# A change to a kernel

A Trainium2 kernel in raw Bass. Each change is traced through the code before it is run; then its result is given, and at the end why.

## The inputs

The reference program's inputs, by name, type and shape:

~~~text
L0_attn_x: float32 [4, 512, 1024]
L0_ffn_W_base: float32 [1024, 1024]
L0_ffn_b_base: float32 [1024]
L0_ffn_W_gate: float32 [8, 1024]
L0_ffn_A: float32 [8, 16, 1024]
L0_ffn_B: float32 [8, 1024, 16]
L1_attn_wq_a: float32 [256, 1024]
L1_attn_q_a_ln_w: float32 [256]
L1_attn_wq_b: float32 [4096, 256]
L1_attn_wkv_a: float32 [128, 1024]
L1_attn_kv_a_ln_w: float32 [64]
L1_attn_wkv_b: float32 [6144, 64]
L1_attn_wo: float32 [1024, 4096]
L1_ffn_W: float32 [1024, 1024]
L1_ffn_b: float32 [1024]
L1_ffn_A: float32 [8, 16, 1024]
L1_ffn_B: float32 [8, 1024, 16]
L1_ffn_router_W: float32 [8, 1024]
L1_ffn_router_b: float32 [8]
~~~

## The kernel

This version passes the check below. Parts that the changes do not touch are left out, as marked.

~~~python
import math
from contextlib import ExitStack
import numpy as np
import concourse.bass as bass
from concourse import mybir
F = mybir.dt.float32
R = mybir.dt.float32r
H16 = mybir.dt.float16
BF = mybir.dt.bfloat16
U32 = mybir.dt.uint32
ALU = mybir.AluOpType
ACT = mybir.ActivationFunctionType
AX = mybir.AxisListType
NT = 16
D = 1024
KD = 8
# ... lines 17 to 21 left out
C_ID, C_COS, C_SIN, C_MEAN, C_MASK, C_SEL, C_IOTA, C_N = 0, 128, 384, 640, 1152, 1280, 1288, 1296
# ... lines 23 to 25 left out
class Queue:
    def __init__(self, sem):
        self.sem, self.ops, self.key = sem, [], 0
    def put(self, fn, toks, tok=None):
# ... lines 30 to 33 left out
    def do(self, fn, *toks):
        return self.put(fn, toks, Token(self.sem))
    def run(self, fn, *toks):
        self.put(fn, toks)
    def dma(self, out, in_, slot, *toks):
        slot.n += 16
        self.put(lambda e, s=slot.sem: e.dma_start(out, in_).then_inc(s, 16), toks)
        return Token(slot.sem, slot.n)
# ... lines 42 to 44 left out
        for _, _, _, tok in self.ops:
# ... lines 46 to 48 left out
    def issue(self, e):
        seen = {}
        def wait(toks):
            for tok in toks:
                if isinstance(tok, (list, tuple)):
                    wait(tok)
                elif tok is not None and seen.get(id(tok.sem), 0) < tok.val:
                    seen[id(tok.sem)] = tok.val
                    e.wait_ge(tok.sem, tok.val)
        for _, toks, fn, tok in self.ops:
# ... lines 59 to 68 left out
class Phase:
    def __init__(self, nc, name):
        self.nc, self.name, self.ctx, self.k = nc, name, ExitStack(), 0
        self.pe, self.act, self.dve, self.pool, self.sp = [
            Queue(self.ctx.enter_context(nc.semaphore(f"{name}_{e}"))) for e in ("pe", "act", "dve", "pool", "sp")]
    def sb(self, name, shape, dt=F):
        return self.ctx.enter_context(self.nc.sbuf_tensor(f"{self.name}_{name}", shape, dt))
    def bank(self, name, dt=F):
        n = 512 if dt == F else 1024
        return self.ctx.enter_context(self.nc.psum_tensor(f"{self.name}_{name}", [128, n], dt))
    def slot(self):
        self.k += 1
        return Slot(self.ctx.enter_context(self.nc.semaphore(f"{self.name}_s{self.k}")))
# ... lines 82 to 91 left out
class Ring:
    def __init__(self, bufs):
        self.bufs, self.i, self.free = bufs, -1, [[] for _ in bufs]
    def next(self):
        self.i = (self.i + 1) % len(self.bufs)
        return self.i, self.bufs[self.i], self.free[self.i]
# ... lines 98 to 100 left out
def mm3(q, out, a, b, start, stop, *toks, sig=False, **kw):
    mm(q, out, a[0], b[0], start, False, *toks, **kw)
    mm(q, out, a[0], b[1], False, False, **kw)
    return mm(q, out, a[1], b[0], False, stop, sig=sig, **kw)
def f(ap):
    return ap.bitcast(F)
class Norm:
    def __init__(self, ph, n, half):
        self.ph, self.half = ph, half
        self.st = Ring([ph.sb(f"st{i}", [128, 2, 6]) for i in range(n)])
        self.mv = Ring([ph.sb(f"mv{i}", [128, 4]) for i in range(n)])
    def stats(self, x, *toks):
        ph = self.ph
        _, st, _ = self.st.next()
        i, mv, free = self.mv.next()
# ... lines 116 to 118 left out
        t = ph.pool.do(lambda e: e.tensor_scalar(mv[:, 2:3], mv[:, 1:2], 1e-5, None, ALU.add), t)
        t = ph.pool.do(lambda e: e.tensor_tensor(mv[:, 3:4], mv[:, 2:3], self.half, ALU.pow), t)
# ... lines 121 to 126 left out
        self.mv.free[i] = [t]
        return t
    def apply(self, h, x, s, *toks):
        i, mv, t = s
        t = self.ph.dve.do(lambda e: e.tensor_scalar(h, x, mv[:, 0:1], mv[:, 3:4], ALU.subtract, ALU.mult), t, *toks)
        self.mv.free[i] = [t]
        return t
def layers(nc, a, out):
    root = ExitStack()
    with root:
        def sb(name, shape, dt=F):
# ... lines 138 to 144 stand in the diff
        maskb = sb("maskb", [128, 128], BF)
        half = sb("half", [128, 1])
        ident = cst[:, C_ID:C_ID + 128]
        xb = sb("xb", [128, NT, D])
        g = dict(nc=nc, a=a, out=out, wbd=wbd, mwd=mwd, otd=otd, cst=cst, vec=vec, identb=identb, maskb=maskb,
                 half=half[:, 0:1], ident=ident, xb=xb)
        first(**g)
        lora_layer(0, **g)
        with ExitStack() as mid:
            def m(name, shape, dt=F):
# ... lines 155 to 160 stand in the diff
        out_projection(**g)
        lora_layer(1, **g)
def first(nc, a, wbd, mwd, cst, vec, identb, maskb, half, ident, xb, **_):
    ph = Phase(nc, "A")
    pe, act, dve, pool, sp = ph.pe, ph.act, ph.dve, ph.pool, ph.sp
    s_c = ph.slot()
    sp.dma(cst[:, :], a["cst"], s_c)
    t_cst = sp.dma(vec[:, :], a["vec"], s_c)
    t_half = pool.do(lambda e: e.memset(half, -0.5))
    act.do(lambda e: e.activation(identb[:, :], ident, ACT.Copy), t_cst)
    act.do(lambda e: e.activation(maskb[:, :], cst[:, C_MASK:C_MASK + 128], ACT.Copy))
    hT = ph.sb("hT", [128, KD, 2048])
    xs = [ph.slot() for _ in range(4)]
    hb = Ring([ph.sb(f"h{i}", [128, D]) for i in range(2)])
    tr = Ring([ph.bank(f"tr{i}") for i in range(2)])
    ob = Ring([ph.bank(f"ob{i}") for i in range(2)])
    mb_ = [ph.bank(f"m{i}") for i in range(2)]
    wb_ = [ph.bank(f"w{i}") for i in range(2)]
    norm = Norm(ph, 3, half)
    t_x = []
    for i in range(4):
        t_x.append(sp.dma(xb[:, 4 * i:4 * i + 4, :], a["x"][512 * i:512 * i + 512, :].rearrange("(t p) d -> p t d", p=128), xs[i]))
# ... lines 183 to 185 left out
    s_g, s_v = ph.slot(), ph.slot()
    t_wv = sp.dma(wv[:, :, :], a["wv"], s_v)
# ... lines 188 to 192 left out
    free = dict(wqn=[], mb=[[], []], wb=[[], []])
# ... lines 194 to 198 left out
    def load_wo(kt):
        i, w, fr = wo.next()
        loaded[kt] = (i, w, sp.dma(w[:, :, :], a["wo"][256 * kt:256 * kt + 256, :].rearrange("(h j) d -> j h d", j=128), s_wo[i], fr))
    def absorbed(G):
        t_in = loaded["g"]
        done = []
# ... lines 205 to 210 left out
        for k in range(2):
            n, o, fr = bst.next()
# ... lines 213 to 219 left out
        for hf in range(2):
# ... lines 221 to 227 left out
        wo.free[i] = [t]
# ... lines 229 to 236 left out
    def apply(t):
        i, h, fr = hb.next()
# ... lines 239 to 242 left out
    for t in range(NT):
# ... lines 244 to 248 left out
        for q in range(2):
            b, ps, fb = tr.next()
            for k in range(4):
                tt = mm(pe, ps[:, 128 * k:128 * k + 128], h[:, 128 * (4 * q + k):128 * (4 * q + k) + 128], ident, True, True,
                        ta, fb, t_cst, sig=(k == 3), is_transpose=True)
            dst = hT[:, 4 * q:4 * q + 4, 128 * t:128 * t + 128]
# ... lines 255 to 258 left out
        hb.free[i] = [tt]
# ... lines 260 to 266 left out
    junk.free = [[hb.free[0]]]
# ... lines 268 to 270 left out
    acr.free = [[], [hb.free[1]]]
    SC = 1.0 / (512.0 ** 0.5)
    xv = xb[:, :, :].rearrange("p (n c) d -> p n c d", n=4)
    def scores(j, n, m, toks):
# ... lines 275 to 278 left out
        else:
            i, jk, fr = junk.next()
# ... lines 281 to 319 left out
        b, ps, fb = ob.next()
# ... lines 321 to 326 left out
        dst = xv[:, :, c, 128 * j:128 * j + 128]
        src = ps[:, :].rearrange("p (n c) -> p n c", n=4)
        ob.free[b] = [dve.do(lambda e, d=dst, s=src: e.tensor_tensor(d, s, d, ALU.add), t)]
# ... lines 330 to 336 left out
        toks = []
# ... lines 338 to 344 left out
    kt = 3
    for j in range(KD):
        toks = []
# ... lines 348 to 361 left out
    sp.wait([s.all() for s in s_bst + s_mst])
    ph.end()
def lora_layer(L, nc, a, out, cst, vec, half, ident, xb, **_):
    ph = Phase(nc, f"F{L}")
    pe, act, dve, pool, sp = ph.pe, ph.act, ph.dve, ph.pool, ph.sp
    WT = [ph.sb("wh", [128, KD, W0N], R), ph.sb("wl", [128, KD, W0N], R)]
    BT = [ph.sb("bh", [128, D], R), ph.sb("bl", [128, D], R)]
    bias = ph.sb("bias", [128, D])
    raw = Ring([ph.sb(f"raw{i}", [128, 4, 392]) for i in range(2)])
# ... lines 371 to 374 left out
    landed, t_w = [], {}
    def load_part(n):
        c, q = parts[n]
        i, r, fr = raw.next()
        if c < 3:
            c0, w = CH[c]
            td = sp.dma(r[:, :, 0:w], w_v[:, 4 * q:4 * q + 4, c0:c0 + w], s_raw[i], fr)
        else:
            td = sp.dma(r[:, 0:4, 0:256], a[f"B{L}"].rearrange("p (q n) -> p q n", q=4), s_raw[i], fr)
        landed.append((i, r, td))
    def split_part(n):
        c, q = parts[n]
        i, r, td = landed[n]
        if c < 3:
            c0, w = CH[c]
            src = r[:, :, 0:w]
            hi, lo = [x[:, 4 * q:4 * q + 4, c0:c0 + w] for x in WT]
        else:
            src = r[:, 0:4, 0:256]
            hi, lo = [x[:, :].rearrange("p (q n) -> p q n", q=4) for x in BT]
        t1 = act.do(lambda e: e.activation(hi, src, ACT.Copy), td)
        t2 = dve.do(lambda e: e.tensor_tensor(lo, src, f(hi), ALU.subtract), t1)
        raw.free[i] = [t2]
        t_w[c, q] = [t1, t2]
        if n + 2 < len(parts):
            load_part(n + 2)
# ... lines 401 to 404 left out
    hT = Ring([(ph.sb(f"hTh{i}", [128, KD, 128], R), ph.sb(f"hTl{i}", [128, KD, 128], R)) for i in range(2)])
    tr = Ring([ph.bank(f"tr{i}") for i in range(2)])
    ob = Ring([[ph.bank(f"o{i}{c}") for c in range(3)] for i in range(2)])
# ... lines 408 to 413 left out
    st, ht, res = {}, {}, {}
# ... lines 415 to 417 left out
    def s1(t):
        i, h, fr = hb.next()
        ta = norm.apply(h[:, :], xb[:, t, :], st[t], fr)
        tb = pool.do(lambda e: e.tensor_tensor(xb[:, t, :], xb[:, t, :], bias[:, :], ALU.add), ta, t_bias)
        hs[t] = (i, h, ta, tb)
    def s2(t):
        i, h, ta, tb = hs[t]
        n, (hi, lo), fh = hT.next()
        done = []
        for q in range(2):
            b, ps, fb = tr.next()
            for k in range(4):
                tt = mm(pe, ps[:, 128 * k:128 * k + 128], h[:, 128 * (4 * q + k):128 * (4 * q + k) + 128], ident, True, True,
                        ta, fb, sig=(k == 3), is_transpose=True)
            src = ps[:, :].rearrange("p (k c) -> p k c", k=4)
            t1 = act.do(lambda e, q=q, s=src: e.activation(hi[:, 4 * q:4 * q + 4, :], s, ACT.Copy), tt, fh)
            t2 = dve.do(lambda e, q=q, s=src: e.tensor_tensor(lo[:, 4 * q:4 * q + 4, :], s, f(hi[:, 4 * q:4 * q + 4, :]), ALU.subtract), t1, fh)
            tr.free[b] = [t2]
            done.append([t1, t2])
        hb.free[i] = [tt]
        ht[t] = (n, hi, lo, done, tb)
    def turn(src, scale, tok, fr_scale=()):
        n, (hi, lo), fh = hwT.next()
        b, ps, fb = tr.next()
        tt = mm(pe, ps[:, 0:128], src, ident, True, True, tok, fb, sig=True, is_transpose=True)
        t1 = act.do(lambda e: e.activation(hi[:, :], ps[:, 0:128], ACT.Copy), tt, fh)
        t2 = dve.do(lambda e: e.tensor_tensor(lo[:, :], ps[:, 0:128], f(hi[:, :]), ALU.subtract), t1, fh)
        tr.free[b] = [t2]
        return n, hi, lo, [t1, t2], tt
    def chunk(t, banks, c, fo):
        n, hi, lo, done, _ = ht[t]
        c0, w = CH[c]
        for k in range(KD):
            tk = mm3(pe, banks[c][:, 0:w], (hi[:, k, :], lo[:, k, :]), (WT[0][:, k, c0:c0 + w], WT[1][:, k, c0:c0 + w]),
                     k == 0, k == KD - 1, done[k // 4], t_w[c, k // 4], fo, sig=(k == KD - 1))
        return tk
    def gate(t, banks, tk):
        si, s, fs = sm.next()
        _, ix, _ = mi.next()
        t_ = dve.do(lambda e: e.tensor_copy(s[:, 0:8], banks[0][:, 0:8]), tk, fs)
        t_ = dve.do(lambda e: e.max(s[:, 8:16], s[:, 0:8]), t_)
        tx = dve.do(lambda e: e.max_index(ix[:, :], s[:, 8:16], s[:, 0:8]), t_)
        t_ = dve.do(lambda e: e.tensor_tensor(s[:, 16:17], s[:, 9:10], s[:, 8:9], ALU.subtract), t_)
        te = act.do(lambda e: e.activation(s[:, 17:18], s[:, 16:17], ACT.Exp), t_)
        tf = dve.do(lambda e: e.tensor_copy(s[:, 18:20], ix[:, 0:2]), tx)
        t_ = dve.do(lambda e: e.tensor_scalar(s[:, 20:21], s[:, 17:18], 1.0, None, ALU.add), te)
        t_ = dve.do(lambda e: e.reciprocal(s[:, 21:22], s[:, 20:21]), t_)
        t2 = dve.do(lambda e: e.tensor_tensor(s[:, 22:23], s[:, 17:18], s[:, 21:22], ALU.mult), t_)
        io = cst[:, C_IOTA:C_IOTA + 8]
        t3 = dve.do(lambda e: e.tensor_scalar(s[:, 24:32], io, s[:, 18:19], s[:, 21:22], ALU.is_equal, ALU.mult), tf, t_)
        t4 = dve.do(lambda e: e.tensor_scalar(s[:, 32:40], io, s[:, 19:20], s[:, 22:23], ALU.is_equal, ALU.mult), t2)
        t5 = dve.do(lambda e: e.tensor_tensor(s[:, 40:48], s[:, 24:32], s[:, 32:40], ALU.add), t3, t4)
        wi, w, fw = hw.next()
        rb = s[:, 40:48].unsqueeze(2).to_broadcast([128, 8, 16])
        t6 = dve.do(lambda e: e.tensor_tensor(w[:, :].rearrange("p (e r) -> p e r", e=8),
                                              banks[0][:, 8:136].rearrange("p (e r) -> p e r", e=8), rb, ALU.mult), t5, fw)
        sm.free[si] = [t6]
        return wi, w, t6
    def finish(t, o, banks, toks, extra):
        last = []
        for c, (b0, w) in enumerate([(136, 256), (0, 384), (0, 384)]):
            x0 = [0, 256, 640][c]
            dst = xb[:, t, x0:x0 + w]
            last.append(dve.do(lambda e, c=c, b0=b0, w=w, d=dst: e.tensor_tensor(d, banks[c][:, b0:b0 + w], d, ALU.add), toks[c], extra))
        return last
    def adapt(t, o, banks, g, tw, tb):
        wi, w, t6 = g
        n, hi, lo, tt, tfree = tw
        hw.free[wi] = [tfree]
        toks = []
        for c, (b0, wd) in enumerate([(136, 256), (0, 384), (0, 384)]):
            x0 = [0, 256, 640][c]
            toks.append(mm3(pe, banks[c][:, b0:b0 + wd], (hi[:, :], lo[:, :]), (BT[0][:, x0:x0 + wd], BT[1][:, x0:x0 + wd]),
                            False, True, tt, t_w[3, 0], t6, sig=True, skip_group_check=True))
        hwT.free[n] = [toks[2]]
        ob.free[o] = finish(t, o, banks, toks, tb)
    def begin():
        for t in range(3):
            s0(t)
        s1(0)
        s2(0)
        split_part(0)
        split_part(1)
        s1(1)
    def ahead(t):
        if t + 3 < NT:
            s0(t + 3)
        if t + 2 < NT:
            s1(t + 2)
    begin()
    if L == 0:
        for t in range(NT):
            o, banks, fo = ob.next()
            n, _, _, _, tb = ht[t]
            ahead(t)
            tk = chunk(t, banks, 0, fo)
            g = gate(t, banks, tk)
            if t + 1 < NT:
                s2(t + 1)
            if t == 0:
                split_part(2)
                split_part(3)
            chunk(t, banks, 1, fo)
            if t == 0:
                split_part(4)
                split_part(5)
            tw = turn(g[1][:, :], None, g[2])
            tk = chunk(t, banks, 2, fo)
            hT.free[n] = [tk]
            if t == 0:
                split_part(6)
            adapt(t, o, banks, g, tw, tb)
        ph.end()
        return
    ta_ = ph.sb("ta", [128, 4, 128])
    lg = ph.sb("lg", [128, 4, 8])
    rt = ph.sb("rt", [128, 40])
    s_out = ph.slot()
    free = dict(ta=[], lg=[], rt=[])
    def s2_routed(t):
        o, banks, fo = ob.next()
        n, _, _, _, tb = ht[t]
        ahead(t)
        toks = [chunk(t, banks, 0, fo)]
        i = t % 4
        t1 = act.do(lambda e: e.activation(lg[:, i, :], banks[0][:, 0:8], ACT.Copy), toks[0], free["lg"])
        t2 = act.do(lambda e: e.activation(ta_[:, i, :], banks[0][:, 8:136], ACT.Copy), free["ta"])
        if t + 1 < NT:
            s2(t + 1)
        for c in (1, 2):
            if t == 0:
                split_part(2 * c)
                split_part(2 * c + 1)
            toks.append(chunk(t, banks, c, fo))
        if t == 0:
            split_part(6)
        hT.free[n] = [toks[2]]
        last = finish(t, o, banks, toks, [tb, t2])
        ob.free[o] = last
        return t1, t2, last
    def s3_routed(b):
        _, ps, fb = tr.next()
        bi = tr.i
        for i in range(4):
            tk = mm(pe, ps[:, 0:8], cst[:, C_MEAN + 128 * i:C_MEAN + 128 * i + 128], lg[:, i, :], i == 0, i == 3,
                    res[4 * b + i][0], fb, sig=(i == 3))
        free["lg"] = [tk]
        t_ = dve.do(lambda e: e.tensor_tensor(rt[:, 0:8], ps[:, 0:8], vec[:, 8:16], ALU.add), tk, free["rt"])
        tr.free[bi] = [t_]
        t_ = dve.do(lambda e: e.tensor_reduce(rt[:, 8:9], rt[:, 0:8], AX.X, ALU.max, negate=True), t_)
        t_ = act.do(lambda e: e.activation(rt[:, 16:24], rt[:, 0:8], ACT.Exp, bias=rt[:, 8:9], accum_out=rt[:, 9:10]), t_)
        t1 = dve.do(lambda e: e.reciprocal(rt[:, 10:11], rt[:, 9:10]), t_)
        t2 = dve.do(lambda e: e.tensor_tensor_reduce(rt[:, 24:32], rt[:, 16:24], cst[:, C_SEL:C_SEL + 8], 1.0, 0.0,
                                                     ALU.mult, ALU.add, rt[:, 11:12]), t_)
        t_r = dve.do(lambda e: e.tensor_scalar(rt[:, 12:13], rt[:, 11:12], rt[:, 10:11], 2.0, ALU.mult, ALU.mult), t1, t2)
        lastr = []
        for i in range(4):
            t = 4 * b + i
            n, (hi, lo), fh = hwT.next()
            k, ps, fb = tr.next()
            tt = mm(pe, ps[:, 0:128], ta_[:, i, :], ident, True, True, res[t][1], fb, sig=True, is_transpose=True)
            t1 = act.do(lambda e, hi=hi, ps=ps: e.activation(hi[:, :], ps[:, 0:128], ACT.Copy, scale=rt[:, 12:13]), tt, fh, t_r)
            t2 = dve.do(lambda e, hi=hi, lo=lo, ps=ps: e.scalar_tensor_tensor(lo[:, :], ps[:, 0:128], rt[:, 12:13], f(hi[:, :]),
                                                                              ALU.mult, ALU.subtract), t1, fh)
            tr.free[k] = [t2]
            for c in range(2):
                k, ps, fb = tr.next()
                tk = mm3(pe, ps[:, :], (hi[:, :], lo[:, :]), (BT[0][:, 512 * c:512 * c + 512], BT[1][:, 512 * c:512 * c + 512]),
                         True, True, t1, t2, fb, t_w[3, 0], sig=True)
                dst = xb[:, t, 512 * c:512 * c + 512]
                td = dve.do(lambda e, d=dst, ps=ps: e.tensor_tensor(d, ps[:, :], d, ALU.add), tk, res[t][2])
                tr.free[k] = [td]
            hwT.free[n] = [tk]
            free["ta"] = [tt]
            lastr = [t1, t2]
            sp.dma(out[128 * t:128 * t + 128, :], xb[:, t, :], s_out, td)
        free["rt"] = lastr
    for t in range(NT):
        res[t] = s2_routed(t)
        if t % 4 == 3:
            s3_routed(t // 4)
    sp.wait(s_out.all())
    ph.end()
def projections(nc, a, cst, vec, half, ident, xb, qT, kT, v, **_):
    ph = Phase(nc, "C")
    pe, act, dve, pool, sp = ph.pe, ph.act, ph.dve, ph.pool, ph.sp
    WN = 384
    WT = [ph.sb("wh", [128, KD, WN], R), ph.sb("wl", [128, KD, WN], R)]
    raw = ph.sb("raw", [128, KD, WN])
    s_w = [ph.slot() for _ in range(4)]
    t_w = []
    def split_part(n):
        k = 2 * n
        td = sp.dma(raw[:, k:k + 2, :], a["wa"].rearrange("(k p) n -> p k n", p=128)[:, k:k + 2, :], s_w[n])
        t1 = act.do(lambda e: e.activation(WT[0][:, k:k + 2, :], raw[:, k:k + 2, :], ACT.Copy), td)
        t2 = dve.do(lambda e: e.tensor_tensor(WT[1][:, k:k + 2, :], raw[:, k:k + 2, :], f(WT[0][:, k:k + 2, :]), ALU.subtract), t1)
        t_w.extend([[t1, t2]] * 2)
    hb = Ring([ph.sb(f"h{i}", [128, D]) for i in range(2)])
    hT = Ring([(ph.sb(f"hTh{i}", [128, KD, 128], R), ph.sb(f"hTl{i}", [128, KD, 128], R)) for i in range(2)])
    tr = Ring([ph.bank(f"tr{i}") for i in range(3)])
    ob = Ring([ph.bank(f"o{i}") for i in range(2)])
    t3 = Ring([ph.bank(f"t3{i}") for i in range(2)])
    norm = Norm(ph, 3, half)
    ss = Ring([ph.sb(f"ss{i}", [128, 8]) for i in range(2)])
# ... lines 622 to 624 left out
    st, ht, res = {}, {}, {}
    def s0(t):
        st[t] = norm.stats(xb[:, t, :])
    hs = {}
    def s1(t):
        i, h, fr = hb.next()
        hs[t] = (i, h, norm.apply_act(h[:, :], xb[:, t, :], st[t], fr))
    def s1t(t):
        i, h, ta = hs[t]
        n, (hi, lo), fh = hT.next()
        done = []
        for q in range(2):
            b, ps, fb = tr.next()
            for k in range(4):
                tt = mm(pe, ps[:, 128 * k:128 * k + 128], h[:, 128 * (4 * q + k):128 * (4 * q + k) + 128], ident, True, True,
                        ta, fb, sig=(k == 3), is_transpose=True)
            src = ps[:, :].rearrange("p (k c) -> p k c", k=4)
            t1 = act.do(lambda e, q=q, s=src: e.activation(hi[:, 4 * q:4 * q + 4, :], s, ACT.Copy), tt, fh)
            t2 = dve.do(lambda e, q=q, s=src: e.tensor_tensor(lo[:, 4 * q:4 * q + 4, :], s, f(hi[:, 4 * q:4 * q + 4, :]), ALU.subtract), t1, fh)
            tr.free[b] = [t2]
            done += [t1, t2]
        hb.free[i] = [tt]
        ht[t] = (n, hi, lo, done)
    def s2(t):
        o, ps, fo = ob.next()
        n, hi, lo, done = ht[t]
        for k in range(KD):
            tk = mm3(pe, ps[:, 0:WN], (hi[:, k, :], lo[:, k, :]), (WT[0][:, k, :], WT[1][:, k, :]), k == 0, k == KD - 1,
                     done, t_w[k], fo, sig=(k == KD - 1))
        hT.free[n] = [tk]
        res[t] = (o, ps, tk)
    prev = {"j": None}
    def s3(t):
        o, ps, tk = res[t]
        si, s, fs = ss.next()
        t1 = act.do(lambda e: e.activation(junk[:, 0:256], ps[:, 0:256], ACT.Square, accum_out=s[:, 0:1]), tk, fs, prev["j"])
        t2 = act.do(lambda e: e.activation(junk[:, 0:64], ps[:, 256:320], ACT.Square, accum_out=s[:, 1:2]), t1)
        prev["j"] = t2
        sq = t2
        t1 = pool.do(lambda e: e.tensor_scalar(s[:, 2:3], s[:, 0:1], 1.0 / 256, 1e-6, ALU.mult, ALU.add), t1)
        t2 = pool.do(lambda e: e.tensor_scalar(s[:, 3:4], s[:, 1:2], 1.0 / 64, 1e-6, ALU.mult, ALU.add), t2)
        t3_ = pool.do(lambda e: e.tensor_tensor(s[:, 4:6], s[:, 2:4], half.to_broadcast([128, 2]), ALU.pow), t1, t2)
        i, q, fq = qk.next()
        mi, m, _ = tm.next()
        b4 = t % 4
        cos, sin = cst[:, C_COS + 64 * b4:C_COS + 64 * b4 + 64], cst[:, C_SIN + 64 * b4:C_SIN + 64 * b4 + 64]
# ... lines 671 to 673 left out
        r4 = dve.do(lambda e: e.tensor_tensor(q[:, 320:384], q[:, 320:384], m[:, :], ALU.add), r1, r2, r3)
        n1 = dve.do(lambda e: e.tensor_scalar(q[:, 0:256], ps[:, 0:256], s[:, 4:5], None, ALU.mult), t3_, fq)
        n2 = dve.do(lambda e: e.tensor_scalar(q[:, 256:320], ps[:, 256:320], s[:, 5:6], None, ALU.mult))
        ob.free[o] = [n2, prev["j"]]
        ss.free[si] = [n2]
        v1 = act.do(lambda e: e.activation(v[0][:, t, :], q[:, 256:320], ACT.Copy), n2)
        v2 = dve.do(lambda e: e.tensor_tensor(v[1][:, t, :], q[:, 256:320], v[0][:, t, :], ALU.subtract), v1)
        posts[t] = (i, q, v2, [n1, n2, r4])
    posts = {}
    def s4(t):
        i, q, v2, ready = posts[t]
        b, p3, fb = t3.next()
        for c in range(3):
            tt = mm(pe, p3[:, 128 * c:128 * c + 128], q[:, 128 * c:128 * c + 128], ident, True, True, ready, fb,
                    sig=(c == 2), is_transpose=True)
        qk.free[i] = [tt, v2]
        parts = []
        for c in range(3):
            hi, lo = [(qT[j][:, c, 128 * t:128 * t + 128] if c < 2 else kT[j][:, 128 * t:128 * t + 128]) for j in range(2)]
            parts.append((hi, lo, vec[:, [0, 1, 3][c]:[0, 1, 3][c] + 1], p3[:, 128 * c:128 * c + 128]))
        for hi, lo, w, src in parts:
            t1 = act.do(lambda e, hi=hi, w=w, src=src: e.activation(hi, src, ACT.Copy, scale=w), tt)
        for hi, lo, w, src in parts:
            t2 = dve.do(lambda e, hi=hi, lo=lo, w=w, src=src: e.scalar_tensor_tensor(lo, src, w, f(hi), ALU.mult, ALU.subtract), t1)
        t3.free[b] = [t2]
    s0(0)
    s0(1)
    s1(0)
    for n in range(4):
        split_part(n)
        if n == 1:
            s1t(0)
            s1(1)
            s0(2)
    for t in range(NT + 2):
        if t + 3 < NT:
            s0(t + 3)
        if t < NT:
            s2(t)
        if t + 2 < NT:
            s1(t + 2)
        if 1 <= t <= NT:
            s3(t - 1)
        if t + 1 < NT:
            s1t(t + 1)
        if t >= 2:
            s4(t - 2)
    ph.end()
STAGES = [("s3", 0), ("pa", -1), ("s2", 0), ("pb", -1), ("s1", 0), ("pc", -1), ("s0", 0), ("q", 6), ("tq", 2), ("v", -2), ("to", -2)]
# ... lines 723 to 733 stand in the diff
    QT = Ring([(ph.sb(f"QTh{i}", [128, 512], R), ph.sb(f"QTl{i}", [128, 512], R)) for i in range(2)])
    P = Ring([ph.sb(f"P{i}", [128, 4, 512]) for i in range(2)])
# ... lines 736 to 742 stand in the diff
    PTb = Ring([ph.bank(f"PT{i}") for i in range(BANKS[2])])
    Ob = Ring([ph.bank(f"O{i}") for i in range(BANKS[3])]) if BANKS[3] else qb
    POFF = [0, 512, 896, 1152]
    units = [(g, b, h) for g in range(8) for b in range(4) for h in range(4)]
    wt, qd, st = {}, {}, {}
    raws = {"free": []}
    def load_w(g):
        sp.dma(wraw[:, :, 0:256], wbd[g, :, :, :], s_wb, raws["free"])
        raws[g] = sp.dma(wraw[:, :, 256:512], a["wpe"][g], s_wb)
    def split_w(g, k):
        if k == 0:
            i, w, fr = wb.next()
            wt[g] = (i, w, [], fr)
        i, w, tw, fr = wt[g]
        t1 = pool.do(lambda e: e.tensor_copy(w[0][:, k, :], wraw[:, k, :]), raws[g], fr)
        tw.append(pool.do(lambda e: e.tensor_tensor(w[1][:, k, :], wraw[:, k, :], f(w[0][:, k, :]), ALU.subtract), t1))
# ... lines 759 to 767 stand in the diff
            if (b, tt) in ((2, 0), (2, 2)):
                split_w(g + 1, tt // 2)
        wi, w, tw, _ = wt[g]
        if tt == 0:
            i, q, fq = qs.next()
            qd[g, b] = [i, q, fq, []]
        i, q, fq, toks = qd[g, b]
        bi, ps, fb = qb.next()
        tok = 128 * (4 * b + tt)
        for k in range(2):
            tk = mm3(pe, ps[:, :], (qT[0][:, k, tok:tok + 128], qT[1][:, k, tok:tok + 128]), (w[0][:, k, :], w[1][:, k, :]),
                     k == 0, k == 1, tw, fb, sig=(k == 1))
        if (b, tt) == (3, 3):
            wb.free[wi] = [tk]
# ... lines 782 to 784 left out
        _, m, _ = t2b.next()
# ... lines 786 to 788 left out
        cos, sin = cst[:, C_COS + 64 * tt:C_COS + 64 * tt + 64], cst[:, C_SIN + 64 * tt:C_SIN + 64 * tt + 64]
        t0 = act.do(lambda e: e.activation(qv[:, :, 0:64], pn, ACT.Copy, scale=QSCALE), tk, fq)
        t1 = dve.do(lambda e: e.tensor_tensor(qv[:, :, 64:128], pp, bc(cos, 64), ALU.mult), t0, fq)
        t2 = dve.do(lambda e: e.tensor_tensor(m[:, :, 0:32], pp[:, :, 32:64], bc(sin[:, 0:32], 32), ALU.mult), tk, fm)
        t3 = dve.do(lambda e: e.tensor_tensor(m[:, :, 32:64], pp[:, :, 0:32], bc(sin[:, 32:64], 32), ALU.mult), tk)
        t4 = pool.do(lambda e: e.tensor_tensor(qv[:, :, 64:128], qv[:, :, 64:128], m[:, :, :], ALU.add), t1, t2, t3)
        t2b.free[mi] = [t4]
        qb.free[bi] = [t0, t3]
        toks += [t0, t4]
    def turn_q(u):
        g, b, h = units[u]
        i, q, _, toks = qd[g, b]
        n, (hi, lo), fh = QT.next()
        bi, ps, fb = qb.next()
# ... lines 803 to 806 left out
        t1 = act.do(lambda e: e.activation(hi[:, :], ps[:, :], ACT.Copy), tk, fh)
        t2 = dve.do(lambda e: e.tensor_tensor(lo[:, :], ps[:, :], f(hi[:, :]), ALU.subtract), t1, fh)
        qb.free[bi] = [t2]
        st[u] = dict(QT=(n, hi, lo, [t1, t2]), P=None, exp={})
    def score(u, i):
# ... lines 812 to 816 left out
        n, hi, lo, tq = s["QT"]
        vi, w, fv = s["sv"]
        pi, p, fp = s["P"]
        bi, ps, fb = Sb.next()
        N = 128 * (i + 1)
        M = max(N, 256)
        k0 = 512 * b
# ... lines 824 to 827 left out
        tk = mm(pe, ps[:, 0:M], ql, kT[0][:, k0:k0 + M], False, True, sig=True)
        if i == 0:
            QT.free[n] = [tk]
        t1 = dve.do(lambda e: e.tensor_reduce(w[:, i:i + 1], ps[:, 0:N], AX.X, ALU.max, negate=True), tk, fv)
        t2 = act.do(lambda e: e.activation(p[:, i, 0:N], ps[:, 0:N], ACT.Exp, bias=w[:, i:i + 1], accum_out=w[:, 4 + i:5 + i]), t1, fp)
        Sb.free[bi] = [t2]
        s["exp"][i] = t2
    def turn_p(u, part):
# ... lines 836 to 839 left out
        n, (hi, lo), fh = s["PT"]
        pi, p, _ = s["P"]
        bi, ps, fb = PTb.next()
# ... lines 843 to 848 left out
        dst = [(0, 512), (512, 512), (1024, 256)][part]
        t1 = act.do(lambda e: e.activation(hi[:, dst[0]:dst[0] + dst[1]], ps[:, 0:dst[1]], ACT.Copy), tk, fh)
        t2 = dve.do(lambda e: e.tensor_tensor(lo[:, dst[0]:dst[0] + dst[1]], ps[:, 0:dst[1]], hi[:, dst[0]:dst[0] + dst[1]], ALU.subtract), t1, fh)
        PTb.free[bi] = [t2]
# ... lines 853 to 856 left out
    def values(u):
        g, b, h = units[u]
        s = st[u]
        n, (hi, lo), _ = s["PT"]
        bi, ps, fb = Ob.next()
        for i in range(4):
            for j in range(i + 1):
                c = AT[j] + 128 * (i - j)
                t = 4 * b + j
                mm(pe, ps[:, 64 * i:64 * i + 64], hi[:, c:c + 128], v[0][:, t, :], j == 0, False, s["pt"], fb)
                mm(pe, ps[:, 64 * i:64 * i + 64], hi[:, c:c + 128], v[1][:, t, :], False, False)
                tk = mm(pe, ps[:, 64 * i:64 * i + 64], lo[:, c:c + 128], v[0][:, t, :], False, j == i, sig=(i == 3 and j == 3))
        PT.free[n] = [tk]
        vi, w, _ = s["sv"]
        t1 = dve.do(lambda e: e.reciprocal(w[:, 8:12], w[:, 4:8]), [s["exp"][i] for i in range(4)])
# ... lines 872 to 874 left out
        oi, o, fo = st["os"]
        hp = 64 * (u % 2)
        rb = w[:, 8:12].unsqueeze(2).to_broadcast([128, 4, 64])
        t2 = dve.do(lambda e: e.tensor_tensor(o[:, :, hp:hp + 64], ps[:, 0:256].rearrange("p (i r) -> p i r", i=4), rb, ALU.mult), tk, t1, fo)
        Ob.free[bi] = [t2]
        sv.free[vi] = [t2]
        st["ost"].append(t2)
    def turn_o(u):
        g, b, h = units[u]
        kt = (4 * g + h) // 2
        oi, o, _ = st["os"]
        bi, ps, fb = qb.next()
# ... lines 887 to 899 stand in the diff
            "q": lambda u: query(*units[u][:2], u % 4), "tq": turn_q, "v": values, "to": lambda u: turn_o(u) if u % 2 else None}
    lags = [lag for _, lag in STAGES]
    for u in range(-max(lags), NU - min(lags)):
        for n, (name, lag) in enumerate(STAGES):
            if not 0 <= u + lag < NU:
                continue
            pe.key = pool.key = sp.key = u
            act.key = u + ORDER_ACT.index(name) / 32 if name in ORDER_ACT else u
            dve.key = u + ORDER_DVE.index(name) / 32
            todo[name](u + lag)
    for q in (pe, act, dve, pool, sp):
        q.key = NU + 99
    sp.wait([s.all() for s in s_ot])
    ph.end()
def out_projection(nc, a, mwd, otd, xb, **_):
    ph = Phase(nc, "E")
# ... lines 916 to 973 stand in the diff
    c[:, C_ID:C_ID + 128] = np.eye(128)
    dim, base, factor = 64, 10000.0, 128.0
    def corr_dim(r):
        return dim * math.log(2048 / (r * 2 * math.pi)) / (2 * math.log(base))
    low, high = max(math.floor(corr_dim(32.0)), 0), min(math.ceil(corr_dim(1.0)), dim - 1)
    hi = high + 0.001 if low == high else float(high)
    ramp = np.clip((np.arange(dim // 2, dtype=np.float32) - low) / (hi - low), 0.0, 1.0)
    keep = 1.0 - ramp
# ... lines 982 to 991 left out
    c[:, C_MEAN:C_MEAN + 512] = np.repeat(w.T[:, :, None], 128, 2).reshape(128, 512)
# ... lines 993 to 996 left out
def layout(i):
# ... lines 998 to 1001 left out
    for L, (G, A, W, B, b) in enumerate([("L0_ffn_W_gate", "L0_ffn_A", "L0_ffn_W_base", "L0_ffn_B", "L0_ffn_b_base"),
                                         ("L1_ffn_router_W", "L1_ffn_A", "L1_ffn_W", "L1_ffn_B", "L1_ffn_b")]):
# ... lines 1004 to 1015 left out
    vec = np.ones((128, 16), np.float32)
# ... lines 1017 to 1033 left out
~~~

## The check

Each version is built for the chip and then run in the instruction-level simulator with its race detector on. The run must end, and the outputs must be finite and agree with the reference within bounds. A version can fail by a data race, a semaphore race, a deadlock, NaN or inf, wrong values, a read of memory that it has not written, or a refusal by the build. The simulator fills memory that was never written with NaN and refuses most reads of bytes that still belong to an earlier tile.

## Change 1, to the kernel above

~~~diff
--- before.py
+++ after.py
@@ -138,7 +138,7 @@
             return root.enter_context(nc.sbuf_tensor(name, shape, dt))
         wbd = nc.dram_tensor("wbd", [8, 128, 2, 256], F, kind="Internal").ap()
         mwd = nc.dram_tensor("mwd", [2, 128, 16, 512], F, kind="Internal").ap()
-        otd = nc.dram_tensor("otd", [2, NT, 128, 16, 128], F, kind="Internal").ap()
+        otd = nc.dram_tensor("otd", [NT, 128, 16, 128], F, kind="Internal").ap()
         cst = sb("cst", [128, C_N])
         vec = sb("vec", [128, 16])
         identb = sb("identb", [128, 128], BF)
@@ -155,6 +155,7 @@
                 return mid.enter_context(nc.sbuf_tensor(name, shape, dt))
             g["qT"] = [m("qTh", [128, 2, 2048], R), m("qTl", [128, 2, 2048], R)]
             g["kT"] = [m("kTh", [128, 2048], R), m("kTl", [128, 2048], R)]
+            g["wb0"], g["wraw"] = (m("wb0h", [128, 2, 512], R), m("wb0l", [128, 2, 512], R)), m("wraw", [128, 2, 512])
             g["v"] = [m("vh", [128, NT, 64], H16), m("vl", [128, NT, 64], H16)]
             projections(**g)
             attention(**g)
@@ -723,11 +724,10 @@
 BANKS = (2, 3, 2, 1)
 ORDER_ACT = ["s3", "s2", "pa", "s1", "pb", "s0", "pc", "q", "tq", "to"]
 ORDER_DVE = ["s3", "s2", "pa", "s1", "pb", "s0", "pc", "q", "tq", "v", "to"]
-def attention(nc, a, wbd, otd, cst, vec, identb, maskb, ident, qT, kT, v, n_units=128, **_):
+def attention(nc, a, wbd, otd, cst, vec, identb, maskb, ident, qT, kT, v, wb0, wraw, n_units=128, **_):
     ph = Phase(nc, "D")
     pe, act, dve, pool, sp = ph.pe, ph.act, ph.dve, ph.pool, ph.sp
-    wb = Ring([(ph.sb(f"wbh{i}", [128, 2, 512], R), ph.sb(f"wbl{i}", [128, 2, 512], R)) for i in range(2)])
-    wraw = ph.sb("wraw", [128, 2, 512])
+    wb = Ring([wb0, (ph.sb("wbh", [128, 2, 512], R), ph.sb("wbl", [128, 2, 512], R))])
     s_wb = ph.slot()
     qs = Ring([ph.sb(f"qs{i}", [128, 4, 4, 128]) for i in range(2)])
     t2b = Ring([ph.sb(f"t2{i}", [128, 4, 64]) for i in range(2)])
@@ -736,7 +736,7 @@
     PT = Ring([(ph.sb(f"PTh{i}", [128, 1280], H16), ph.sb(f"PTl{i}", [128, 1280], H16)) for i in range(2)])
     sv = Ring([ph.sb(f"sv{i}", [128, 16]) for i in range(4)])
     os = Ring([ph.sb(f"os{i}", [128, 4, 128]) for i in range(2)])
-    OT = Ring([(ph.sb(f"OTh{i}", [128, 512], R), ph.sb(f"OTl{i}", [128, 512], R)) for i in range(2)])
+    OT = Ring([ph.sb(f"OT{i}", [128, 512]) for i in range(2)])
     s_ot = [ph.slot() for _ in range(2)]
     qb = Ring([ph.bank(f"q{i}") for i in range(BANKS[0])])
     Sb = Ring([ph.bank(f"S{i}") for i in range(BANKS[1])])
@@ -759,9 +759,7 @@
         raws["free"] = [tw[-1]]
     def query(g, b, tt):
         if (g, b, tt) == (0, 0, 0):
-            load_w(0)
-            split_w(0, 0)
-            split_w(0, 1)
+            wt[0] = (wb.next()[0], wb0, [], None)
         if g + 1 < (n_units + 15) // 16:
             if (b, tt) == (0, 1):
                 load_w(g + 1)
@@ -887,13 +885,11 @@
         for i in range(4):
             tk = mm(pe, ps[:, 128 * i:128 * i + 128], o[:, i, :], ident, True, True, st["ost"], fb, sig=(i == 3), is_transpose=True)
         os.free[oi] = [tk]
-        n, (hi, lo), fh = OT.next()
-        t1 = act.do(lambda e: e.activation(hi[:, :], ps[:, :], ACT.Copy), tk, fh)
-        t2 = dve.do(lambda e: e.tensor_tensor(lo[:, :], ps[:, :], f(hi[:, :]), ALU.subtract), t1, fh)
-        qb.free[bi] = [t2]
-        for hl, x in enumerate((hi, lo)):
-            t = sp.dma(otd[hl, 4 * b:4 * b + 4, :, kt, :].rearrange("t p c -> p t c"), f(x[:, :]).rearrange("p (t c) -> p t c", t=4), s_ot[n], t1, t2)
-        OT.free[n] = [t]
+        n, x, fh = OT.next()
+        t1 = act.do(lambda e: e.activation(x[:, :], ps[:, :], ACT.Copy), tk, fh)
+        qb.free[bi] = [t1]
+        OT.free[n] = [sp.dma(otd[4 * b:4 * b + 4, :, kt, :].rearrange("t p c -> p t c"), x[:, :].rearrange("p (t c) -> p t c", t=4),
+                             s_ot[n], t1)]
     NU = n_units
     todo = {"s3": lambda u: score(u, 3), "s2": lambda u: score(u, 2), "s1": lambda u: score(u, 1), "s0": lambda u: score(u, 0),
             "pa": lambda u: turn_p(u, 0), "pb": lambda u: turn_p(u, 1), "pc": lambda u: turn_p(u, 2),
@@ -916,58 +912,119 @@
     pe, act, dve, pool, sp = ph.pe, ph.act, ph.dve, ph.pool, ph.sp
     M = [ph.sb("mh", [128, 16, 512], R), ph.sb("ml", [128, 16, 512], R)]
     OT = Ring([(ph.sb(f"oh{i}", [128, 16, 128], R), ph.sb(f"ol{i}", [128, 16, 128], R)) for i in range(3)])
-    s_o = [ph.slot() for _ in range(3)]
-    ob = Ring([ph.bank(f"o{i}") for i in range(4)])
-    raw = Ring([ph.sb(f"raw{i}", [128, 2, 512]) for i in range(2)])
-    s_m = [ph.slot() for _ in range(2)]
-    work = [(hf, t) for hf in range(2) for t in range(NT)]
-    ot, free_m, t_m, lots = {}, {}, {}, []
-    def load(n):
-        hf, t = work[n]
+    rawo = Ring([ph.sb(f"ro{i}", [128, 8, 128]) for i in range(3)])
+    rawm = Ring([ph.sb(f"rm{i}", [128, 2, 512]) for i in range(2)])
+    s_o, s_m = [ph.slot() for _ in range(3)], [ph.slot() for _ in range(2)]
+    ob = Ring([ph.bank(f"o{i}") for i in range(6)])
+    t_m, free_m, lots, cols = {}, {}, [], []
+    def split(hi, lo, r, td, fr):
+        t1 = act.do(lambda e: e.activation(hi, r, ACT.Copy), td, fr)
+        return [t1, dve.do(lambda e: e.tensor_tensor(lo, r, f(hi), ALU.subtract), t1)]
+    def load_m(hf, c):
+        i, r, fr = rawm.next()
+        lots.append((c, i, r, sp.dma(r[:, :, :], mwd[hf, :, 2 * c:2 * c + 2, :], s_m[i], fr)))
+    def split_m():
+        c, i, r, td = lots.pop(0)
+        t_m[c] = split(M[0][:, 2 * c:2 * c + 2, :], M[1][:, 2 * c:2 * c + 2, :], r[:, :, :], td, free_m.get(c))
+        rawm.free[i] = t_m[c]
+    def take():
         i, o, fr = OT.next()
-        for hl in range(2):
-            tk = sp.dma(f(o[hl][:, :, :]), otd[hl, t, :, :, :], s_o[i], fr)
-        ot[n] = (i, o, tk)
-    def load_m(hf, c):
-        i, r, fr = raw.next()
-        lots.append((hf, c, i, r, sp.dma(r[:, :, :], mwd[hf, :, 2 * c:2 * c + 2, :], s_m[i], fr)))
-    def split_m():
-        hf, c, i, r, td = lots.pop(0)
-        hi, lo = [x[:, 2 * c:2 * c + 2, :] for x in M]
-        t1 = act.do(lambda e: e.activation(hi, r[:, :, :], ACT.Copy), td, free_m.get(c))
-        t2 = dve.do(lambda e: e.tensor_tensor(lo, r[:, :, :], f(hi), ALU.subtract), t1)
-        raw.free[i] = [t2]
-        t_m[c] = [t1, t2]
-    load_m(0, 0)
-    load(0)
-    load_m(0, 1)
+        return dict(i=i, o=o, fr=fr, t={})
+    def load_o(s, t, k0, n):
+        i, r, fr = rawo.next()
+        cols.append((s, k0, n, i, r, sp.dma(r[:, 0:n, :], otd[t, :, k0:k0 + n, :], s_o[i], fr)))
+    def split_o():
+        s, k0, n, i, r, td = cols.pop(0)
+        tk = split(s["o"][0][:, k0:k0 + n, :], s["o"][1][:, k0:k0 + n, :], r[:, 0:n, :], td, s["fr"])
+        rawo.free[i] = tk
+        for k in range(k0, k0 + n):
+            s["t"][k] = tk
+    def product(s, bank, kts, mark=False):
+        i, ps, fb = bank
+        for kt in kts:
+            tk = mm3(pe, ps[:, :], (s["o"][0][:, kt, :], s["o"][1][:, kt, :]), (M[0][:, kt, :], M[1][:, kt, :]), kt == 0, kt == 15,
+                     s["t"][kt], t_m[kt // 2], fb, sig=True)
+        if mark:
+            free_m[kts[-1] // 2] = [tk]
+        return tk
+    def add(hf, t, s, bank, tk):
+        i, ps, _ = bank
+        OT.free[s["i"]] = [tk]
+        dst = xb[:, t, 512 * hf:512 * hf + 512]
+        ob.free[i] = [dve.do(lambda e: e.tensor_tensor(dst, ps[:, :], dst, ALU.add), tk)]
+    G = 3
+    ss, banks = [take() for _ in range(G)], [ob.next() for _ in range(G)]
+    def land(c):
+        load_m(0, c)
+        for t in range(G):
+            load_o(ss[t], t, 2 * c, 2)
+    land(0)
     for c in range(8):
         split_m()
-        if c + 2 < 8:
-            load_m(0, c + 2)
-        if c == 3:
-            load(1)
-    for n, (hf, t) in enumerate(work):
-        if n + 2 < len(work):
-            load(n + 2)
-        if n == NT - 1:
+        for t in range(G):
+            split_o()
+            if c + 1 < 8:
+                if t == 0:
+                    load_m(0, c + 1)
+                load_o(ss[t], t, 2 * c + 2, 2)
+        for t in range(G):
+            tk = product(ss[t], banks[t], (2 * c, 2 * c + 1))
+            if c == 7:
+                add(0, t, ss[t], banks[t], tk)
+    work = [(0, t) for t in range(G, NT)] + [(1, t) for t in range(NT)]
+    ot = {}
+    def halves(n):
+        return [(n, 0), (n, 8)]
+    queue = [x for n in range(len(work)) for x in halves(n)]
+    pos = {"load": 0, "split": 0}
+    def load_next():
+        if pos["load"] < len(queue):
+            n, k0 = queue[pos["load"]]
+            pos["load"] += 1
+            if k0 == 0:
+                ot[n] = take()
+            load_o(ot[n], work[n][1], k0, 8)
+    def split_next():
+        if pos["split"] < len(queue):
+            pos["split"] += 1
+            split_o()
+    for _ in range(3):
+        load_next()
+    split_next()
+    load_next()
+    split_next()
+    load_next()
+    n = 0
+    while n < len(work):
+        hf, t = work[n]
+        if (hf, t) == (0, NT - 2):
             load_m(1, 0)
             load_m(1, 1)
-        i, o, to = ot[n]
-        bi, ps, fb = ob.next()
-        for kt in range(16):
-            tk = mm3(pe, ps[:, :], (o[0][:, kt, :], o[1][:, kt, :]), (M[0][:, kt, :], M[1][:, kt, :]), kt == 0, kt == 15,
-                     to, t_m[kt // 2], fb, sig=(kt % 2 == 1))
-            if kt % 2 == 1 and n == NT - 1:
-                free_m[kt // 2] = [tk]
-        if n == NT - 1:
+            banks = [ob.next(), ob.next()]
+            while pos["split"] < 2 * (n + 2):
+                split_next()
+                load_next()
             for c in range(8):
+                for i in range(2):
+                    tk = product(ot[n + i], banks[i], (2 * c, 2 * c + 1), i == 1)
+                    if c == 7:
+                        add(hf, t + i, ot[n + i], banks[i], tk)
                 split_m()
                 if c + 2 < 8:
                     load_m(1, c + 2)
-        OT.free[i] = [tk]
-        dst = xb[:, t, 512 * hf:512 * hf + 512]
-        ob.free[bi] = [dve.do(lambda e, d=dst, ps=ps: e.tensor_tensor(d, ps[:, :], d, ALU.add), tk)]
+            for _ in range(2):
+                split_next()
+                load_next()
+            n += 2
+            continue
+        bank = ob.next()
+        for k0 in (0, 8):
+            tk = product(ot[n], bank, range(k0, k0 + 8))
+            while pos["split"] < min(len(queue), 2 * (n + 1) + 2 * (k0 // 8) + 1):
+                split_next()
+                load_next()
+        add(hf, t, ot[n], bank, tk)
+        n += 1
     ph.end()
 def shape_constants():
     c = np.zeros((128, C_N), np.float32)
~~~

### Trace

1. Hunks in order.
- `otd` loses its leading 2 and becomes `[NT, 128, 16, 128]` DRAM.
- `layers` allocates `wb0` (pair of `[128, 2, 512]` R) and `wraw` in the `mid` stack, stored in `g`.
- `attention` takes `wb0, wraw`; ring `wb` keeps `wb0` as slot 0 and one own pair as slot 1.
- Attention's `OT` becomes two plain F buffers.
- `query` at (0,0,0) drops `load_w(0)`, `split_w(0,0)`, `split_w(0,1)` and sets `wt[0]` with an empty token list.
- `turn_o` does one ACT copy and one DMA per call.
- `out_projection` is rewritten: rings `rawo` (3), `rawm` (2), `OT` (3 pairs), `ob` (6 banks), queues `lots`, `cols`, `queue`.

2. `otd` shapes. The store writes `otd[4*b:4*b+4, :, kt, :]` rearranged to p, t, c = 128, 4, 128 from `x` seen as `p (t c)` with t=4: shapes agree. The load `otd[t, :, k0:k0+n, :]` is 128, n, 128 into `r[:, 0:n, :]` with n = 2 or 8; `rawo` holds 8. Both sides fit. Attention ends with `sp.wait([s.all() for s in s_ot])`, so all stores land before phase E.

3. `turn_o`. `t1` waits on `tk` and on `fh`, the previous DMA from that buffer; `qb.free[bi] = [t1]` frees the bank after its only remaining reader. The DMA waits on `t1`. ACT reads PSUM and writes SBUF fp32, legal. This hunk is sound.

4. Space. Root holds about 5184 + 64 + 256 + 256 + 4 + 65536 = 71300 bytes per partition.
- Phase E adds M 65536, OT 49152, `rawo` 12288, `rawm` 8192 = 135168, giving 206468 against 208 KiB = 212992 (the Trainium skill's usable figure). It fits with about 6 KiB left.
- Projections sits on root plus mid (32768 + 16384 + 8192 + 4096 + 4096 = 65536), plus 24576 + 12288 + 8192 + 16384 = 61440: 198276, plus `junk`, `qk`, `tm`, whose lines are left out. At a 256-column `junk` and a few 384-column buffers it stays below the limit.
- Attention shrinks by the smaller `OT`. Six banks of `ob` fit in eight.

5. Who writes `wb0` before its first read? Question: with `load_w(0)` and both `split_w(0, k)` gone, which line fills hi and lo for g = 0?
- `wt[0] = (wb.next()[0], wb0, [], None)` has no write and an empty `tw`.
- Then at (0,0,0) `mm3(pe, ps[:, :], (qT...), (w[0][:, k, :], w[1][:, k, :]), k == 0, k == 1, tw, fb, ...)` reads `wb0` (the pair unpacked from `wt[g]`) as the moving operand. The same holds for all 16 (b, tt) of g = 0.
- `wb0` exists only from the `mid` stack, after `first` and `lora_layer(0)`, so neither can name it. The only phase between is `projections(**g)`, with signature `projections(nc, a, cst, vec, half, ident, xb, qT, kT, v, **_)`. It has no `wb0`, `wraw` or `wbd` parameter; those go into `**_`, which no printed line uses. Its DMAs read only `a["wa"]` into its own `raw`; its writes go to buffers of its own and to `qT`, `kT`, `v`.
- Lines 622 to 624 there stand among the ring set-up, and no diff hunk alters them, while the name `wb0` is new in this change. They could not be a writer of a name that did not exist before.
- In attention, `split_w(g + 1, ...)` first runs with g+1 = 1 at b = 2; `wb.next()` gives slot 1. Slot 0 is first written for g = 2, during g = 1.

Hence the first query matmul reads `wb0` with no write ever made to it. This happens on every schedule.

6. What the bytes hold. `wb0` starts near 71300 + 49152 = 120452. If allocation follows the stack, `first`'s `hT` (65536 bytes from the root top) lay over that range, so the bytes may hold an earlier tensor's data instead of the NaN fill. In either case it is a read of bytes never written under this tensor, or of another's leftovers. Were the read let through, scores for g = 0 would be wrong or NaN.

7. Remaining place: `out_projection`, opening group. `land(0)` puts one `rawm` and three `rawo` loads in flight. Trip c = 0: `split_m`, then each `split_o` pops in order and refills its slot with `fr` just set; c = 7 loads nothing. `product` opens with `kt == 0` and stops at 15; three tiles use three different banks, so no zero region is shared. `add` sets `OT.free` for slots 0 to 2. This part closes.

8. Steady loop: `take()` captures `fr` at the call, while `add` replaces the list by `OT.free[s["i"]] = [tk]`. Does the take precede the add of the slot's previous user?
- Before the loop: 5 loads, 2 splits.
- n = 0, k0 = 0: the bound is 3, so one split and load index 5 (n=2, second half).
- n = 0, k0 = 8: the bound is 5; the first split's `load_next` takes index 6 = (3, 0), calling `take()` for slot 0, which n = 0 uses. Only afterwards does `add` for n = 0 set `OT.free[0]`. So `ot[3]["fr"]` holds the token of opening tile t = 0.
- During n = 1, k0 = 8 the bound is 7, so split index 6 writes slot 0's hi on ACT. Its waits are the DMA and that stale token. The DMA waited for `rawo` slot 0's previous split (index 3), which comes on DVE before the add of n = 0. ACT's earlier splits wait only on loads and similarly old tokens.
- Nothing printed orders this ACT write after n = 0's PE reads of the same buffer. The engines run in parallel and are ordered only by semaphores, as the Trainium skill's overview says. This is a second fault, a possible data race, met in phase E, after attention.

9. Second-half `mwd` reload: `free_m` is marked only by the i == 1 product, which is later on PE than the i == 0 product. Matmuls complete in program order per the Trainium skill's TensorE page, so that token covers both.

10. Weighing. The missing fill of `wb0` is certain and is met at the first query of attention; the `OT` overwrite in phase E comes later. The forecast is that the simulator stops on the read of `wb0`, as unwritten memory or another tensor's leftovers; NaN, or the later race, would be the outcome only if that read were let through.

Verdict before the run: it reads memory that it has not written, or goes out of bounds (chance of passing: 4 in 100).

### Result

The version read memory that it had not written, or went out of bounds.

~~~text
RuntimeError: Attempt to read data for sbuf tensor wb0h (id: 77) accessed memory that's potentially conflicting with
  - F0_wl (line 75, 
~~~

## Trying a fix

Step 5 found it: `wb0h`, id 77, is the hi half of `wb0`; step 6's leftovers belong to `F0_wl`, `WT[1]` of `lora_layer(0)`; the text stops after line 75. The missing fill goes into `projections`, keeping the early load. Step 8's stale `fr` is mended too.

~~~diff
--- before.py
+++ after.py
@@ -600,5 +600,5 @@
     sp.wait(s_out.all())
     ph.end()
-def projections(nc, a, cst, vec, half, ident, xb, qT, kT, v, **_):
+def projections(nc, a, wbd, cst, vec, half, ident, xb, qT, kT, v, wb0, wraw, **_):
     ph = Phase(nc, "C")
     pe, act, dve, pool, sp = ph.pe, ph.act, ph.dve, ph.pool, ph.sp
@@ -707,5 +707,13 @@
             s1(1)
             s0(2)
+    s_wb = ph.slot()
+    sp.dma(wraw[:, :, 0:256], wbd[0, :, :, :], s_wb)
+    t_wb = sp.dma(wraw[:, :, 256:512], a["wpe"][0], s_wb)
+    def split_w(k):
+        tc = pool.do(lambda e: e.tensor_copy(wb0[0][:, k, :], wraw[:, k, :]), t_wb)
+        pool.do(lambda e: e.tensor_tensor(wb0[1][:, k, :], wraw[:, k, :], f(wb0[0][:, k, :]), ALU.subtract), tc)
     for t in range(NT + 2):
+        if t in (4, 8):
+            split_w(t // 4 - 1)
         if t + 3 < NT:
             s0(t + 3)
@@ -929,6 +937,6 @@
         rawm.free[i] = t_m[c]
     def take():
-        i, o, fr = OT.next()
-        return dict(i=i, o=o, fr=fr, t={})
+        i, o, _ = OT.next()
+        return dict(i=i, o=o, t={})
     def load_o(s, t, k0, n):
         i, r, fr = rawo.next()
@@ -936,5 +944,5 @@
     def split_o():
         s, k0, n, i, r, td = cols.pop(0)
-        tk = split(s["o"][0][:, k0:k0 + n, :], s["o"][1][:, k0:k0 + n, :], r[:, 0:n, :], td, s["fr"])
+        tk = split(s["o"][0][:, k0:k0 + n, :], s["o"][1][:, k0:k0 + n, :], r[:, 0:n, :], td, OT.free[s["i"]])
         rawo.free[i] = tk
         for k in range(k0, k0 + n):
~~~

Both halves of `wb0` are written for k = 0 and 1 before attention, and later Pool work is awaited by DVE in the same phase. No SBUF is added, only one semaphore. Reading `OT.free` at the split finds the previous tile's product token: index 6 is split at n = 1, after the add of n = 0. The remaining risk is the left-out phase end or another fault hidden in the rewritten projection. Chance of passing: 86 in 100.

The patched version passed the check.

The pass confirms the `wb0` fill; the patched version was not run on a chip. The patch cures the fault. The early load that the try speaks of keeping is not in change 1, which drops `load_w(0)`; the patch adds it in `projections`. It gives up no part of the change, though later Pool work queues behind the `t_wb` waits. Reading `OT.free` at the split mends step 8's place by recount, but no run tested that hunk alone. The order before attention still rests on `ph.end()`, whose lines are left out.

## Why change 1 failed

The deciding rule is the check's: most reads of bytes that still belong to an earlier tile, this one among them, are refused. Before the change, `split_w(0, 0)` and `split_w(0, 1)` wrote the pair, and the tokens in `tw` held the first `mm3` until they had.

By the code, a chip would be harmed too: group 0 queries would use leftover bytes as weights (not run).

The trace in hindsight. The forecast was right, and step 5 decided it. Step 6 was a conditional guess: it named `first`'s `hT` as the earlier owner, while the message names a later occupant of that space; the result settles that leftover data, not the NaN fill, was met. Step 4 could only estimate `junk`, `qk` and `tm`, whose lines are left out, and it passed over the printed `norm` and `ss` buffers of `projections`, 256 bytes per partition in all, which do not alter its conclusion. Step 8's stale token recounts correctly, but no run shows the race. The patched version does not have it.

To carry over. When a change moves a buffer to an outer scope and deletes the code that filled it, find the statement that now writes it before its first read, and check that the phase meant to do so can reach the buffer. Where a ring's free token is captured before the slot's previous user has replaced it, read it later, or find another order that holds the new write behind that user's last read.
